# A change to a kernel

A Trainium2 kernel in raw Bass. Each change is traced through the code before it is run; then its result is given, and at the end why.

## The inputs

From the reference program:

~~~python
kernel_name = 'mk_adaln_ffn_d1_seqx_r4_637a3e'
_drawn_inputs = setup_inputs
def setup_inputs(seed: int=0):
    np.random.seed(seed)
    _w = jnp.asarray
    def _rec_inputs():
        import jax
        import jax.numpy as jnp
        _rk = jax.random.key(seed)
        x = -0.000125 + 0.9999 * jax.random.normal(jax.random.fold_in(_rk, 1), (32, 64, 256), jnp.float32)
        _lenS = 64 - jax.random.randint(jax.random.fold_in(_rk, 7), (32,), 0, max(1, 64 // 4) + 1, jnp.int32)
        _lenS2 = 64 - jax.random.randint(jax.random.fold_in(_rk, 8), (32,), 0, max(1, 64 // 4) + 1, jnp.int32)
        cond_1024 = jax.random.uniform(jax.random.fold_in(_rk, 11), (32, 256), jnp.float32, 0.0, 0.999927)
        return (x, cond_1024)
    x, cond_1024 = _rec_inputs()
    def _L0_cond_setup():
        import jax, jax.numpy as jnp
        import numpy as np
        DT = 0.001
        key = jax.random.key(seed)
        k1, k2 = jax.random.split(key)
        inputs = jax.random.normal(k1, (16, 512, 256), dtype=jnp.float32)
        initial_state = jax.random.uniform(k2, (16, 256), dtype=jnp.float32)
        return {'inputs': inputs, 'initial_state': initial_state}
    _L0_cond_all = _L0_cond_setup()
    _L0_cond_in = {k: v for k, v in _L0_cond_all.items() if k in ()}
    del _L0_cond_all
    def _L0_ffn_setup():
        import jax, jax.numpy as jnp
        import numpy as np
        HID, FFN, E, K = (256, 1024, 8, 2)
        CAP_FACTOR = 1.25
        key = jax.random.key(seed)
        k1, k2, k3, k4 = jax.random.split(key, 4)
        B, T = (4, 512)
        x = jax.random.normal(k1, (B, T, HID), dtype=jnp.float32)
        router_w = jax.random.normal(k2, (E, HID), dtype=jnp.float32) * 0.02
        w1 = jax.random.normal(k3, (E, HID, FFN), dtype=jnp.float32) * 0.02
        w2 = jax.random.normal(k4, (E, FFN, HID), dtype=jnp.float32) * 0.02
        return {'x': x, 'router_w': router_w, 'w1': w1, 'w2': w2}
    _L0_ffn_all = _L0_ffn_setup()
    _L0_ffn_in = {k: v for k, v in _L0_ffn_all.items() if k in ('router_w', 'w1', 'w2')}
    del _L0_ffn_all
    return {'x': x, 'cond_1024': cond_1024, 'L0_ffn_router_w': _L0_ffn_in['router_w'], 'L0_ffn_w1': _L0_ffn_in['w1'], 'L0_ffn_w2': _L0_ffn_in['w2']}
def setup_inputs(seed=0):
    import zlib
    import numpy as np
    out = dict(_drawn_inputs(seed))
    spreads = {}
    factors = {}
    for name, (base, spread) in spreads.items():
        noise = np.random.default_rng([zlib.crc32(name.encode()), seed]).standard_normal(out[name].shape)
        drawn = base * np.exp(spread * noise) if base else spread * noise
        out[name] = jnp.asarray(drawn.astype(out[name].dtype))
    for name, factor in factors.items():
        out[name] = (out[name] * factor).astype(out[name].dtype)
    return out
~~~

## The kernel

This version passes the check below. Parts that the changes do not touch are left out, as marked.

~~~python
from contextlib import ExitStack
import concourse.bass as bass
import numpy as np
from concourse import mybir
F32 = mybir.dt.float32
F32R = mybir.dt.float32r
BF16 = mybir.dt.bfloat16
I32 = mybir.dt.int32
U32 = mybir.dt.uint32
ALU = mybir.AluOpType
ACT = mybir.ActivationFunctionType
AX_X = mybir.AxisListType.X
P = 128
DT = np.float32(0.001)
SPIKE = float(np.float32(1.0) / DT)
TOP_K = 2
CAP_FACTOR = 1.25
HALF_ULP = 2.0 ** -25
RUN_MAX = 0.49
FAR = 4096.0
def adaln_ffn_kernel(nc, x, cond, router_w, w1, w2, out):
    B, T, H = x.shape
    E, _, FFN = w1.shape
    N = B * T
    TILES = N // P
    BPT = P // T
    KC = H // P
    FC = FFN // P
    CH = FC // 2
    CAP = max(1, int(CAP_FACTOR * N / E * TOP_K))
    ST = 2
    SLOTS = ST * P
    PAIRS = P
    HALF = PAIRS // 2
    EVENTS = P
    JM = 8
    D = E // 2
    MI = 3
    LIST = 2 * JM
    FINE = 2.0 ** -17
    X_MAX = RUN_MAX / (T * float(DT)) - 0.05
    WARM_START = 8
    WARM = (3, 3, 3, 3)
    WARM_MID = (2, 2, 2, 1, 1, 2)
    XG = TILES // 2
    GW = 2 * H
    x_tiles = x.rearrange("(j h) t c -> (h t) j c", h=BPT)
    out_tiles = out.rearrange("(j h) t c -> (h t) j c", h=BPT)
    out_rows = out.rearrange("b t c -> (b t) c")
    x_in_rows = x.rearrange("b t c -> (b t) c")
    w1_rows = w1.rearrange("e h f -> (e h) f")
    with ExitStack() as ctx:
        def sb(name, shape, dt=F32):
            return ctx.enter_context(nc.sbuf_tensor(name, shape, dt))
        def psum(name, shape, dt=F32):
            return ctx.enter_context(nc.psum_tensor(name, shape, dt))
        def sem(name):
            return ctx.enter_context(nc.semaphore(name))
        cum_seq = sb("cum_seq", [P, P])
        cum_tile = sb("cum_tile", [P, P], BF16)
        zone = sb("zone", [P, 3 * B - 2], BF16)
        zone_half = sb("zone_half", [P, 3 * B - 2], BF16)
        half_tri = sb("half_tri", [2 * B, 2, 2 * B])
        slot_from = sb("slot_from", [2 * B, SLOTS])
# ... lines 65 to 70 left out
        above = sb("above", [P, 1])
# ... lines 72 to 74 left out
        ident_b = sb("ident_b", [P, P], BF16)
        ident3 = sb("ident3", [3 * B, B], BF16)
        slot1 = sb("slot1", [P, SLOTS], BF16)
        slot_no = sb("slot_no", [P, ST])
        first_two = sb("first_two", [P, TOP_K * E])
        desc = sb("desc", [P, E])
        cond3 = sb("cond3", [3 * B, H])
        theta = sb("theta", [3 * B, H])
        theta_r = sb("theta_r", [3 * B, H])
        theta_mid = sb("theta_mid", [3 * B, H], BF16)
        theta3 = sb("theta3", [3 * B, H], BF16)
        in_range = sb("in_range", [3 * B, H])
        spread = sb("spread", [3 * B, B, T], BF16)
        router_rows = sb("router_rows", [E, H])
        routerT = sb("routerT", [P, KC, E])
        router_s = sb("router_s", [P, KC, E])
        router_r = sb("router_r", [P, KC, E])
        router3 = sb("router3", [P, 3, KC, E], BF16)
        x_sb = sb("x_sb", [P, TILES, H])
        RING = 4
        rate = sb("rate", [P, RING, 2, H])
        spare_sb = sb("spare_sb", [P, TILES, H])
        zero1 = sb("zero1", [P, 1])
        floors = sb("floors", [P, RING, 2, H], BF16)
        x_bound = sb("x_bound", [P, 1])
        x_over = sb("x_over", [P, TILES, H], BF16)
        found = sb("found", [B, LIST])
        rest = sb("rest", [B, H])
        lists = sb("lists", [B, 2 * LIST + 1], BF16)
        more_lists = sb("more_lists", [B, 2 * LIST], BF16)
        signs = sb("signs", [2 * B, H], BF16)
        events = sb("events", [2 * B, 1])
        levels = sb("levels", [2 * B, H], BF16)
        from_slot = sb("from_slot", [2 * B, SLOTS], BF16)
        batch_of = sb("batch_of", [2 * B, SLOTS], BF16)
        own = sb("own", [P, ST, LIST])
        picked = sb("picked", [P, ST, LIST + 1])
        level = sb("level", [P, ST])
        picked_more = sb("picked_more", [P, ST, 2, LIST])
        info = sb("info", [P, ST, 2], BF16)
        lead = sb("lead", [P, ST])
        lead_cum = sb("lead_cum", [P, ST, P], BF16)
        lead_ones = sb("lead_ones", [P, P], BF16)
# ... lines 118 to 143 left out
        PI = 4
# ... lines 145 to 168 left out
        NV = 1 + 1 + 2 + 2 * ST * E + ST * TOP_K
# ... lines 170 to 195 left out
        GQ = 4
        NQ = TILES // GQ
        V = 28
# ... lines 199 to 204 left out
        g_h = w1_got[:, :, :].rearrange("p d f -> p (d f)").rearrange("p (f n) -> p f n", f=FC)
        g_acc = x_sb
        bank = [psum(f"bank{i}", [P, 512]) for i in range(8)]
        consts = sem("consts")
        masks = sem("masks")
        ones_set = sem("ones_set")
        slot1_set = sem("slot1_set")
        cleared = sem("cleared")
        small_in = sem("small_in")
        x_in = [sem(f"x_in{i}") for i in range(XG)]
        w2_in = [sem(f"w2_in{i}") for i in range(E)]
        copied = sem("copied")
        vec = sem("vec")
        theta_set = sem("theta_set")
        theta_rest = sem("theta_rest")
        router_t = sem("router_t")
        router_out = sem("router_out")
        router3_set = sem("router3_set")
        rates = sem("rates")
        rests = sem("rests")
        zone_set = sem("zone_set")
        x_seen = sem("x_seen")
        cums = sem("cums")
        floored = sem("floored")
        signed = sem("signed")
        weighed = sem("weighed")
        events_set = sem("events_set")
        levels_set = sem("levels_set")
        offsets = sem("offsets")
        counts_set = sem("counts_set")
        more_set = sem("more_set")
        lists_set = sem("lists_set")
        fetched = sem("fetched")
        fetched_more = sem("fetched_more")
        level_rows = sem("level_rows")
        spiked = sem("spiked")
        turned_s = sem("turned_s")
        spikesT_out = sem("spikesT_out")
        spikesT_out2 = sem("spikesT_out2")
# ... lines 244 to 307 left out
        CUM = [bank[i] for i in (0, 1, 2, 6)]
# ... lines 309 to 312 left out
        list_ps = bank[5][:, 64:64 + ST * (2 * LIST + 1)].rearrange("p (t i) -> p t i", t=ST)
        more_ps = bank[7][:, 32:32 + ST * 2 * LIST].rearrange("p (t q i) -> p t q i", t=ST, q=2)
        levels_ps = [bank[k][:, 0:H] for k in (0, 3)]
        turned_ps = [bank[k][:, 0:KC * P].rearrange("p (k s) -> p k s", k=KC) for k in (1, 6)]
        lead_ps = bank[3][:, 0:ST]
        logit_s = bank[7][:, 0:ST * E].rearrange("p (t e) -> p t e", t=ST)
        rank_ps_s = bank[5][:, 0:ST * 2 * E].rearrange("p (t e) -> p t e", t=ST)
        place_ps = bank[4][:, 128:128 + ST * 2 * E].rearrange("p (t e) -> p t e", t=ST)
        pair_ps = bank[0][:, 32:32 + PI * D].rearrange("p (d i) -> p d i", d=D)
        verdict_ps = bank[6][0:1, 0:1]
        MAP = [bank[i][:, 0:MI] for i in (0, 1, 6, 7)]
        OUT = [bank[t][:, 0:H] for t in range(ST)]
        HID = [[bank[2], bank[3]], [bank[4], bank[5]]]
        Y = [bank[6][:, 0:H], bank[7][:, 0:H]]
        csum = bank[0][:, 0:KC * P].rearrange("p (k n) -> p k n", k=KC)
        logit = bank[1][:, 0:E]
        rank_ps = bank[2][:, 0:TOP_K * E]
        total_ps = bank[3][:, 0:TOP_K * E]
        block = ctx.enter_context(nc.Block())
        @block.sync
        def _(sp):
            sp.dma_start(cond3[0:B, :], cond).then_inc(small_in, 16)
            for g in range(XG):
                sp.dma_start(x_sb[:, 2 * g:2 * g + 2, :], x_tiles[:, 2 * g:2 * g + 2, :]).then_inc(x_in[g], 16)
            for e in range(E):
                if e == E - 2:
                    for d in range(D):
                        sp.wait_ge(w1_in[d], 16)
                sp.dma_start(w2_sb[:, e, :, :], w2[e].rearrange("(f p) c -> p f c", p=P)).then_inc(w2_in[e], 16)
            for g in range(XG):
                sp.wait_ge(x_in[g], 16)
            sp.dma_start(out_tiles, x_sb[:, :, :]).then_inc(copied, 16)
            sp.wait_ge(copied, 16)
            sp.wait_ge(verdict_set, 1)
            with sp.If(sp.value_load(verdict[0:1, 0:1]) != P * NV):
                sp.wait_ge(added, 16 * ST)
                with sp.Fori(0, TILES) as j:
                    sp.wait_ge(g_rates, j + 1)
                    sp.dma_start(g_x[:, :], x_tiles[:, bass.ds(j, 1), :].rearrange("p a c -> p (a c)")).then_inc(gx_in, 16)
                with sp.Fori(0, E // 2) as pair:
                    for side in range(2):
                        e = pair * 2 + side
                        sp.wait_ge(y_mm, pair * (2 * NQ) + 1)
                        sp.dma_start(g_w1[:, side, :, :], w1[bass.ds(e, 1), :, :].rearrange("e (k p) f -> p (e k) f", p=P)).then_inc(w_in[side], 16)
                        sp.dma_start(g_w2[:, side, :, :], w2[bass.ds(e, 1), :, :].rearrange("e (k p) c -> p (e k) c", p=P)).then_inc(w_in[side], 16)
                sp.wait_ge(y_add, E * NQ * GQ + 1)
                sp.dma_start(out_tiles, g_acc[:, :, :]).then_inc(out_done, 16)
                sp.wait_ge(out_done, 16)
            sp.wait_ge(added, 16 * ST)
        @block.gpsimd
        def _(pool):
            g = nc.gpsimd
            g.memset(ones_b[:, :], 1.0).then_inc(ones_set, 1)
            g.memset(ident3[:, :], 0.0).then_inc(consts, 1)
            g.memset(cum_seq[:, :], 1.0).then_inc(consts, 1)
            g.memset(cum_tile[:, :], 1.0).then_inc(consts, 1)
            g.memset(ident[:, :], 0.0).then_inc(consts, 1)
# ... lines 370 to 378 left out
            pool.wait_ge(consts, 6)
            g.memset(cum_seq[0:T, T:P], 0.0).then_inc(masks, 1)
            g.affine_select(out=ident[:, :], in_=ident[:, :], compare_op=ALU.not_equal, fill=1.0, base=0,
                            pattern=[[-1, P]], channel_multiplier=1).then_inc(masks, 1)
            def numbers(out, pattern, base=0, step=0):
                return g.iota(out, pattern, base=base, channel_multiplier=step,
                              allow_small_or_imprecise_dtypes=True)
            numbers(channel_row[:, :], [[1, H]]).then_inc(consts, 1)
            g.memset(below[:, :], -0.5).then_inc(masks, 1)
            g.memset(above[:, :], 2.0 ** -60).then_inc(masks, 1)
            pool.wait_ge(consts, 7)
            g.tensor_scalar(fine_row[:, :], channel_row[:, :], FINE, 0.0, ALU.mult, ALU.add).then_inc(masks, 1)
            g.memset(middle_row[:, :], float(T // 2)).then_inc(masks, 1)
            g.memset(half_tri[:, :, :], 0.5).then_inc(consts, 1)
            numbers(slot1[:, :], [[1, SLOTS]], 1).then_inc(slot1_set, 1)
# ... lines 394 to 419 left out
            g.memset(ev_info[:, :, 0:E:2, 1], -FAR).then_inc(masks, 1)
            g.memset(ev_info[:, :, 1:E:2, 1], float(H) - FAR).then_inc(masks, 1)
            pool.wait_ge(consts, 10)
            g.memset(odd_from[:, 1:E:2], HALF / P / 2).then_inc(masks, 1)
# ... lines 424 to 428 left out
            g.indirect_dma_start(
                out=x_rows[:, 0, :], out_offset=None, in_=x_in_rows[:, :],
                in_offset=bass.IndirectOffsetOnAxis(ap=far_index[:, 0:1], axis=0),
                bounds_check=N - 1, oob_is_err=False, compute_op=ALU.bypass).then_inc(far_in, 16)
            pool.wait_ge(counts_set, 1)
            g.tensor_tensor(more_lists[:, 0:LIST], found[:, :], lists[:, 0:LIST], ALU.subtract).then_inc(more_set, 1)
            pool.wait_ge(info_set, 1)
            g.tensor_scalar(ev_info[:, :, :, 0], info[:, :, 0].unsqueeze(2).to_broadcast([P, ST, E]), 1.0 / FINE, 1.0,
                            ALU.mult, ALU.add).then_inc(channels_set, 1)
            def gather(d):
                pool.wait_ge(cleared, d + 1)
                pool.wait_ge(indexed, d + 1)
                g.indirect_dma_start(
                    out=w1_got[:, d, :], out_offset=None, in_=w1_rows[:, :],
                    in_offset=bass.IndirectOffsetOnAxis(ap=w1_index[:, d:d + 1], axis=0),
                    bounds_check=E * H - 1, oob_is_err=False, compute_op=ALU.bypass).then_inc(w1_in[d], 16)
            for d in range(D):
                gather(d)
# ... lines 447 to 449 left out
            for t in range(ST):
                g.indirect_dma_start(
                    out=x_rows[:, t, :], out_offset=None, in_=x_in_rows[:, :],
                    in_offset=bass.IndirectOffsetOnAxis(ap=out_index[:, t:t + 1], axis=0),
                    bounds_check=N - 1, oob_is_err=False, compute_op=ALU.bypass).then_inc(rows_in, 16)
            pool.wait_ge(copied, 16)
            for t in range(ST):
                pool.wait_ge(out_set, t + 1)
                g.indirect_dma_start(
                    out=out_rows[:, :], out_offset=bass.IndirectOffsetOnAxis(ap=out_index[:, t:t + 1], axis=0),
                    in_=ffn_out[:, t, :], in_offset=None, bounds_check=N - 1, oob_is_err=False,
                    compute_op=ALU.bypass).then_inc(added, 16)
            pool.wait_ge(added, 16 * ST)
        MASKS = 30
        @block.tensor
        def _(pe):
            def keep_warm(n):
                for _ in range(n):
                    nc.tensor.matmul(bank[2][:, 0:4 * P], ones_b[:, :],
                                     ones_b[:, :].unsqueeze(1).to_broadcast([P, 4, P]), start=True, stop=True)
            def cumulate(g):
                if g >= len(CUM):
                    pe.wait_ge(floored, g - len(CUM) + 1)
                pe.wait_ge(rates, g + 1)
                nc.tensor.matmul(CUM[g % 4][:, 0:GW], cum_seq[:, :], rate[:, g % RING, :, :].rearrange("p j c -> p (j c)"),
                                 start=True, stop=False)
                pe.wait_ge(theta_set, 2)
                for i in range(2):
                    j = 2 * g + i
                    mm = nc.tensor.matmul(CUM[g % 4][:, i * H:(i + 1) * H],
                                          spread[:, BPT * j:BPT * (j + 1), :].rearrange("k b t -> k (b t)"),
                                          theta3[:, :], start=False, stop=(i == 1))
                mm.then_inc(cums, 1)
            def weigh(g):
                pe.wait_ge(floored, g + 1)
                part = zone
                for i in range(2):
                    at = B - 2 - BPT * (2 * g + i)
                    mm = nc.tensor.matmul(q2_ps, part[:, at:at + 2 * B], floors[:, g % RING, i, :],
                                          start=False, stop=(g == XG - 1 and i == 1))
                mm.then_inc(weighed, 1)
            pe.wait_ge(ones_set, 1)
            keep_warm(WARM_START)
            pe.wait_ge(few_in, 16)
            pe.wait_ge(masks, 5)
            for k in range(KC):
                mm = nc.tensor.transpose(bank[5][:, k * E:(k + 1) * E], router_rows[:, k * P:(k + 1) * P], ident[0:E, 0:E])
            mm.then_inc(router_t, 1)
            keep_warm(3)
            for g in range(XG):
                cumulate(g)
                if g == 0:
                    pe.wait_ge(masks, MASKS)
                    pe.wait_ge(zone_set, 2 * BPT)
                    nc.tensor.matmul(q2_ps, ones_b[0:1, 0:2 * B], fine_row[:, :], start=True, stop=False)
                    nc.tensor.matmul(q2_ps, ones_b[0:1, 0:2 * B], middle_row[:, :], start=False, stop=False)
                if g:
                    weigh(g - 1)
            weigh(XG - 1)
            keep_warm(WARM_MID[0])
            pe.wait_ge(events_set, 1)
# ... lines 511 to 534 left out
            nc.tensor.matmul(lead_ps[:, 1:2], cum_tile[:, :], info[:, 1, 1:2], start=True, stop=False)
            nc.tensor.matmul(lead_ps[:, 1:2], ones_b[:, :], info[:, 0, 1:2], start=False, stop=True).then_inc(lead_counts, 1)
            pe.wait_ge(router3_set, 1)
            for t in range(ST):
                pe.wait_ge((spikesT_out, spikesT_out2)[t], 1)
# ... lines 540 to 567 left out
            def make_map(d):
                n = 0
                if d == 0:
                    pe.wait_ge(channels_set, 1)
                    pe.wait_ge(pairs_set, 1)
                for e in (2 * d, 2 * d + 1):
                    pe.wait_ge(maps_set, e + 1)
                    for t in range(ST):
                        mm = nc.tensor.matmul(MAP[d], ev_lane[:, t, e, :], ev_info[:, t, e, :],
                                              start=(n == 0), stop=(n == 2 * ST - 1))
                        n += 1
                mm.then_inc(mapped, 1)
            def take_pairs():
                pe.wait_ge(info_set2, 1)
                pe.wait_ge(pairs_mapped, E)
                for d in range(D):
                    for side in range(2):
                        at = slice(side * HALF, (side + 1) * HALF)
                        for t in range(ST):
                            mm = nc.tensor.matmul(pair_ps[at, d, :], pair_map[:, t, 2 * d + side, :], pair_info[:, t, :, 2 * d + side],
                                                  start=(t == 0), stop=(t == ST - 1))
                mm.then_inc(pair_mm, 1)
            def hidden(d):
                pe.wait_ge(w1_in[d], 16)
                pe.wait_ge(map_out, d + 1)
                for half in range(2):
                    if d >= 2:
                        pe.wait_ge(h_done, 2 * (d - 2) + half + 1)
                    for i in range(CH):
                        f = half * CH + i
                        mm = nc.tensor.matmul(HID[d % 2][half][:, i * PAIRS:(i + 1) * PAIRS],
                                              w1_got[:, d, f * P:(f + 1) * P], ev_pair[:, d, :], start=True, stop=True)
                    mm.then_inc(h_ready, 1)
# ... lines 601 to 614 left out
            def combine(d):
                pe.wait_ge(paired, d + 1)
                if d == D - 1:
                    pe.wait_ge(y_set, d + 1)
                    for t in range(ST):
                        nc.tensor.matmul(OUT[t], to_out[:, d, t * P:(t + 1) * P].bitcast(F32), y[:, d % 2, :],
                                         start=False, stop=True).then_inc(combined, 1)
                else:
                    pe.wait_ge(y_hi_set, d + 1)
                    pe.wait_ge(y_lo_set, d + 1)
                    for t in range(ST):
                        nc.tensor.matmul(OUT[t], to_out[:, d, t * P:(t + 1) * P], y_hi[:, d % 2, :], start=(d == 0), stop=False)
                        nc.tensor.matmul(OUT[t], to_out[:, d, t * P:(t + 1) * P], y_lo[:, d % 2, :],
                                         start=False, stop=False).then_inc(combined, 1)
            for d in range(D):
                make_map(d)
# ... lines 631 to 683 left out
                            pe.wait_ge(y_add, step * GQ + 1)
                            for s in range(GQ):
                                for f in range(FC):
                                    mm = nc.tensor.matmul(bank[2 + s][:, 0:H], g_h[:, f, s * P:(s + 1) * P], g_w2[:, side, f, :],
                                                          start=(f == 0), stop=(f == FC - 1))
                            mm.then_inc(y_mm, 1)
        @block.scalar
        def _(act):
            for i in range(1, 3):
                act.dma_start(cond3[i * B:(i + 1) * B, :], cond).then_inc(small_in, 16)
            act.dma_start(router_rows[:, :], router_w).then_inc(few_in, 16)
            def clear_got(d):
                nc.scalar.copy(w1_got[:, d, :], zero1[:, 0:1].to_broadcast([P, FFN])).then_inc(cleared, 1)
            act.wait_ge(warm_set, 2)
            clear_got(0)
            clear_got(1)
            act.wait_ge(theta_rest, 1)
            nc.scalar.copy(theta3[B:2 * B, :], theta_r[B:2 * B, :]).then_inc(theta_set, 1)
            for g in range(XG):
                act.wait_ge(x_in[g], 16)
                if g >= RING:
                    act.wait_ge(cums, g - RING + 1)
                nc.scalar.activation(rate[:, g % RING, :, :].rearrange("p j c -> p (j c)"),
                                     x_sb[:, 2 * g:2 * g + 2, :].rearrange("p j c -> p (j c)"),
                                     ACT.Relu, scale=float(DT)).then_inc(rates, 1)
            act.wait_ge(masks, MASKS)
            nc.scalar.activation(warm[:, 1:2], warm[:, 0:1], ACT.Exp).then_inc(warmed, 1)
            act.wait_ge(weighed, XG)
            nc.scalar.activation(signs[B:2 * B, :], q_act_ps, ACT.Sign, bias=below[B:2 * B, 0:1],
                                 accum_out=events[B:2 * B, 0:1]).then_inc(events_set, 1)
            nc.scalar.activation(levels[B:2 * B, :], q_act_ps, ACT.Copy, bias=1.0).then_inc(levels_set, 1)
            def gelu(d):
                if d >= 2:
                    act.wait_ge(y_ready, d - 1)
                for half in range(2):
                    act.wait_ge(h_ready, 2 * d + half + 1)
                    nc.scalar.activation(hT[:, d % 2, half * CH:(half + 1) * CH, :].rearrange("p f n -> p (f n)"),
                                         HID[d % 2][half][:, 0:CH * PAIRS], ACT.Gelu, scale=SPIKE).then_inc(h_done, 1)
            act.wait_ge(turned_s, 1)
            nc.scalar.copy(spikesT[:, :, 0:P], turned_ps[0]).then_inc(spikesT_out, 1)
            act.wait_ge(lead_set, 1)
            for t in range(ST):
                nc.scalar.activation(lead_cum[:, t, :], cum_tile[:, :], ACT.Copy, scale=lead[:, t:t + 1]).then_inc(lead_mats, 1)
            nc.scalar.activation(lead_ones[:, :], ones_b[:, :], ACT.Copy, scale=lead[:, 0:1]).then_inc(lead_mats, 1)
            act.wait_ge(inactive_set, 2)
            for t in range(ST):
                nc.scalar.activation(limit[:, t, :], first_two[:, :], ACT.Identity, scale=inactive[:, t:t + 1],
                                     bias=room_left[:, t:t + 1]).then_inc(limit_set, 1)
            act.wait_ge(placed_set, 1)
            nc.scalar.copy(ev_info[:, :, :, 2], placed_at[:, :, 0, :]).then_inc(pairs_set, 1)
            clear_got(2)
            clear_got(3)
            act.wait_ge(shift_set, 1)
            nc.scalar.activation(expo[:, :, :], shifted[:, :, :], ACT.Exp).then_inc(exps, 1)
            act.wait_ge(warmed, 1)
            nc.scalar.activation(warm[:, 2:3], warm[:, 0:1], ACT.Gelu).then_inc(warmed, 1)
            for g in range(XG):
                act.wait_ge(x_in[g], 16)
            nc.scalar.activation(x_over[:, :, :].rearrange("p j c -> p (j c)"), x_sb[:, :, :].rearrange("p j c -> p (j c)"),
                                 ACT.Relu, bias=x_bound[:, 0:1], accum_out=faults[:, 0:1]).then_inc(x_seen, 1)
            def round_y(d):
                act.wait_ge(y_set, d + 1)
                if d >= 2:
                    act.wait_ge(combined, ST * (d - 1))
                nc.scalar.copy(y_hi[:, d % 2, :], y[:, d % 2, :]).then_inc(y_hi_set, 1)
            for d in range(D):
                gelu(d)
                if d >= 1:
                    round_y(d - 1)
            act.wait_ge(verdict_set, 1)
            with act.If(act.value_load(verdict[0:1, 0:1]) != P * NV):
                act.wait_ge(added, 16 * ST)
                act.sem_inc(h_act, 1)
                with act.Fori(0, TILES) as j:
                    act.wait_ge(g_max, j + 1)
                    nc.scalar.activation(g_e[:, :], logit, ACT.Exp, bias=g_one[:, 1:2]).then_inc(g_exps, 1)
                with act.Fori(0, E * NQ) as step:
                    for f in range(FC):
                        act.wait_ge(h_mm, step * FC + f + 1)
                        if f == 0:
                            act.wait_ge(y_mm, step + 1)
                        nc.scalar.activation(g_h[:, f, :], bank[f % 2][:, 0:GQ * P], ACT.Gelu).then_inc(h_act, 1)
        @block.vector
        def _(dve):
            v = nc.vector
            steps = [0]
            def link(ins):
                steps[0] += 1
                ins.then_inc(vec, 1)
                dve.wait_ge(vec, steps[0])
            def loose(ins):
                steps[0] += 1
                ins.then_inc(vec, 1)
            v.memset(warm[:, 0:1], 0.0).then_inc(warm_set, 1)
            v.memset(zero1[:, :], 0.0).then_inc(warm_set, 1)
            loose(v.memset(carry_f[:, :], 1.0))
            loose(v.memset(zone[:, :], 0.0))
            loose(v.memset(zone_half[:, :], 0.0))
            dve.wait_ge(vec, steps[0])
            for row, col in ((0, B - 2), (T, B - 1)):
                v.memset(zone[row:row + T, col:col + B + 1:B], 1.0).then_inc(zone_set, 1)
                v.memset(zone_half[row:row + T, col:col + B + 1:B], 0.5).then_inc(zone_set, 1)
            dve.wait_ge(masks, 3)
            loose(v.tensor_copy(spread[:, :, :], ident3[:, :].unsqueeze(2).to_broadcast([3 * B, B, T])))
            dve.wait_ge(small_in, 3 * 16)
            link(v.tensor_scalar(theta[:, :], cond3[:, :], -1.0, HALF_ULP, ALU.add, ALU.add))
            link(v.tensor_copy(theta3[:, :], theta[:, :]))
            steps[0] += 1
            v.tensor_tensor(theta_r[:, :], theta[:, :], theta3[:, :], ALU.subtract).then_inc(vec, 1)
            dve.wait_ge(vec, steps[0])
            v.tensor_copy(theta_mid[2 * B:, :], theta_r[2 * B:, :]).then_inc(theta_rest, 1)
            dve.wait_ge(theta_rest, 1)
            v.tensor_tensor(theta3[2 * B:, :], theta_r[2 * B:, :], theta_mid[2 * B:, :], ALU.subtract).then_inc(theta_set, 1)
            dve.wait_ge(router_t, 1)
            v.tensor_copy(routerT[:, :, :], bank[5][:, 0:KC * E].rearrange("p (k e) -> p k e", k=KC)).then_inc(router_out, 1)
            for g in range(XG):
                dve.wait_ge(cums, g + 1)
                if g >= RING:
                    dve.wait_ge(weighed, g - RING + 1)
                v.tensor_scalar(floors[:, g % RING, :, :].rearrange("p j c -> p (j c)"), CUM[g % 4][:, 0:GW],
                                0.0, -0.5, ALU.is_ge, ALU.add).then_inc(floored, 1)
                dve.wait_ge(vec, steps[0])
                if g == 0:
                    dve.wait_ge(router_out, 1)
                    loose(v.tensor_scalar(router_s[:, :, :], routerT[:, :, :], SPIKE, None, ALU.mult))
                if g == 1:
                    loose(v.tensor_copy(router3[:, 0, :, :], router_s[:, :, :]))
                if g == 2:
                    loose(v.tensor_tensor(router_r[:, :, :], router_s[:, :, :], router3[:, 0, :, :], ALU.subtract))
                if g == 3:
                    loose(v.tensor_copy(router3[:, 1, :, :], router_r[:, :, :]))
                if g == 4:
                    v.tensor_tensor(router3[:, 2, :, :], router_r[:, :, :], router3[:, 1, :, :], ALU.subtract).then_inc(router3_set, 1)
            dve.wait_ge(weighed, XG)
            link(v.max(found[:, 0:JM], q_ps))
            link(v.match_replace(rest[:, :], found[:, 0:JM], q_ps, -1.0))
            link(v.max(found[:, JM:LIST], rest[:, :]))
            v.tensor_copy(lists[:, 0:LIST], found[:, :]).then_inc(counts_set, 1)
            dve.wait_ge(masks, MASKS)
            dve.wait_ge(counts_set, 1)
            v.tensor_tensor(more_lists[:, LIST + 1:2 * LIST], lists[:, 1:LIST], lists[:, 0:LIST - 1], ALU.is_lt).then_inc(more_set, 1)
            dve.wait_ge(offsets, 1)
            link(v.tensor_scalar(from_slot[:, :], slot_from[:, :], offset_ps[:, 0:1], None, ALU.is_gt))
            v.tensor_scalar(lists[:, LIST:2 * LIST], list_no[:, :], offset_ps[0:B, 0:1], None, ALU.add)
            v.scalar_tensor_tensor(batch_of[:, :], slot_to[:, :], offset_ps[:, 1:2], from_slot[:, :], ALU.is_le, ALU.mult).then_inc(lists_set, 1)
            loose(v.tensor_tensor(faults[0:B, 2:3], offset_ps[0:B, 1:2], slot_to[0:B, SLOTS - 1:SLOTS], ALU.subtract))
            loose(v.tensor_scalar(faults[B:2 * B, 3:4], events[B:2 * B, 0:1], 0.5, float(H // 2 - LIST), ALU.mult, ALU.add))
            dve.wait_ge(fetched, 1)
            link(v.tensor_tensor(own[:, :, :], list_ps[:, :, LIST:2 * LIST], slot_no[:, :].unsqueeze(2).to_broadcast([P, ST, LIST]),
                                 ALU.is_equal))
            link(v.tensor_tensor(picked[:, :, 0:LIST], list_ps[:, :, 0:LIST], own[:, :, :], ALU.mult))
            link(v.tensor_reduce(level[:, :], picked[:, :, :], AX_X, ALU.add))
            for t in range(ST):
                dve.wait_ge(level_rows, t + 1)
                v.tensor_scalar(spikes[:, t, :], levels_ps[t], level[:, t:t + 1], None, ALU.is_equal).then_inc(spiked, 1)
            dve.wait_ge(fetched_more, 1)
            link(v.tensor_tensor(picked_more[:, :, :, :], more_ps, own[:, :, :].unsqueeze(2).to_broadcast([P, ST, 2, LIST]), ALU.mult))
            with nc.allow_low_precision("one term of a row is not zero, and it has at most eight bits"):
                v.tensor_reduce(info[:, :, :], picked_more[:, :, :, :], AX_X, ALU.add).then_inc(info_set, 1)
# ... lines 843 to 847 left out
            dve.wait_ge(lead_counts, 1)
            v.scalar_tensor_tensor(inactive[:, :], lead_ps, -1.0, token_no[:, :], ALU.add, ALU.subtract).then_inc(inactive_set, 1)
            link(v.tensor_scalar(unused[:, :], list_ps[:, :, 2 * LIST], 0.0, FAR, ALU.is_equal, ALU.mult))
            v.tensor_scalar(room_left[:, :], unused[:, :], -1.0, float(CAP + 1), ALU.mult, ALU.add).then_inc(inactive_set, 1)
            dve.wait_ge(logits, 1)
            for t in range(ST):
                loose(v.max(best[:, t, :], logit_s[:, t, :]))
            dve.wait_ge(vec, steps[0])
            v.tensor_tensor(chosen[:, :, :].rearrange("p t (k e) -> p t k e", k=TOP_K),
                            logit_s.unsqueeze(2).to_broadcast([P, ST, TOP_K, E]),
                            best[:, :, 0:TOP_K].unsqueeze(3).to_broadcast([P, ST, TOP_K, E]), ALU.is_equal).then_inc(chose, 1)
            dve.wait_ge(limit_set, ST)
            dve.wait_ge(chose, 1)
            loose(v.tensor_tensor(limit_c[:, :, :], limit[:, :, :], chosen[:, :, :], ALU.mult))
            dve.wait_ge(ranked, 1)
            dve.wait_ge(vec, steps[0])
            link(v.tensor_tensor(kept[:, :, :], rank_ps_s, limit_c[:, :, :], ALU.is_lt))
            v.tensor_tensor(routed[:, :, :], kept[:, :, 0:E], kept[:, :, E:2 * E], ALU.add).then_inc(routes, 1)
            dve.wait_ge(placed, 1)
            dve.wait_ge(routes, 1)
            v.tensor_tensor(placed_at[:, :, :, :], place_ps.rearrange("p t (q e) -> p t q e", q=2),
                            routed[:, :, :].unsqueeze(2).to_broadcast([P, ST, 2, E]), ALU.mult).then_inc(placed_set, 1)
            dve.wait_ge(placed_set, 1)
            def make_lanes(e):
                for t in range(ST):
                    ins = v.tensor_scalar(ev_lane[:, t, e, :], slot1[:, 0:EVENTS], placed_at[:, t, 1, e:e + 1], None, ALU.is_equal)
                ins.then_inc(maps_set, 1)
            def make_index(d):
                dve.wait_ge(mapped, d + 1)
                link(v.tensor_copy(map_got[:, d, :], MAP[d]))
                v.scalar_tensor_tensor(w1_index[:, d:d + 1], map_got[:, d, 0:1], 2 * d * H - 1 + FAR, map_got[:, d, 1:2],
                                       ALU.add, ALU.add).then_inc(indexed, 1)
            def pair_events(d):
                v.tensor_scalar(ev_pair[:, d, :], slot1[:, 0:PAIRS], map_got[:, d, 2:3], None, ALU.is_equal).then_inc(map_out, 1)
            def take_y(d):
                dve.wait_ge(y_ready, d + 1)
                if d >= 2:
                    dve.wait_ge(combined, ST * (d - 1))
                v.tensor_scalar(y[:, d % 2, :], Y[d % 2], pair_gate[:, d:d + 1], None, ALU.mult).then_inc(y_set, 1)
            def rest_y(d):
                dve.wait_ge(y_hi_set, d + 1)
                v.tensor_tensor(y_lo[:, d % 2, :], y[:, d % 2, :], y_hi[:, d % 2, :], ALU.subtract).then_inc(y_lo_set, 1)
            make_lanes(0)
            make_lanes(1)
# ... lines 892 to 895 left out
            v.tensor_tensor(shifted[:, :, :], best[:, :, 0:TOP_K], best[:, :, 0].unsqueeze(2).to_broadcast([P, ST, TOP_K]),
                            ALU.subtract).then_inc(shift_set, 1)
            pair_events(0)
            make_lanes(4)
# ... lines 900 to 916 left out
            for k, (dst, gate) in enumerate(((gates_a, gate1), (gates_b, gate2))):
                loose(v.tensor_tensor(dst[:, :, :], kept[:, :, k * E:(k + 1) * E],
                                      gate[:, :].unsqueeze(2).to_broadcast([P, ST, E]), ALU.mult))
            dve.wait_ge(vec, steps[0])
            link(v.tensor_tensor(gates[:, :, :], gates_a[:, :, :], gates_b[:, :, :], ALU.add))
            link(v.tensor_copy(pair_info[:, :, 0, :], gates[:, :, :]))
            link(v.tensor_tensor(gates_r[:, :, :], gates[:, :, :], pair_info[:, :, 0, :], ALU.subtract))
            link(v.tensor_copy(pair_info[:, :, 1, :], gates_r[:, :, :]))
            loose(v.scalar_tensor_tensor(pair_info[:, :, 3, :], slot_no[:, :].unsqueeze(2).to_broadcast([P, ST, E]), 1.0,
                                         lead[:, :].unsqueeze(2).to_broadcast([P, ST, E]), ALU.add, ALU.mult))
            v.tensor_tensor(pair_info[:, :, 2, :], gates_r[:, :, :], pair_info[:, :, 1, :], ALU.subtract).then_inc(info_set2, 1)
            for e in range(E):
                for t in range(ST):
# ... lines 930 to 937 left out
            for d in range(D):
                v.tensor_scalar(to_out[:, d, :], slot1[:, :], pairs[:, d, 3:4], None, ALU.is_equal).then_inc(paired, 1)
            rest_y(0)
            C = 1
# ... lines 942 to 959 left out
            dve.wait_ge(x_seen, 1)
            dve.wait_ge(vec, steps[0])
            take_y(1)
            rest_y(1)
# ... lines 964 to 976 left out
            with dve.If(dve.value_load(verdict[0:1, 0:1]) != P * NV):
# ... lines 978 to 982 left out
                def set_up(ins):
                    setup[0] += 1
                    ins.then_inc(turned_out, 1)
                    dve.wait_ge(turned_out, setup[0])
# ... lines 987 to 992 left out
                with dve.Fori(0, TILES) as j:
                    done = [0]
                    def link(ins):
                        done[0] += 1
                        ins.then_inc(g_vec, 1)
                        dve.wait_ge(g_vec, j * V + done[0])
                    one = lambda n: g_one[:, n:n + 1]
                    dve.wait_ge(gx_in, j * 16 + 16)
                    v.tensor_scalar(g_rate[:, :], g_x[:, :], 0.0, float(DT), ALU.max, ALU.mult).then_inc(g_rates, 1)
                    dve.wait_ge(g_cums, j + 1)
                    for k in range(KC):
# ... lines 1004 to 1013 left out
                    for k in range(KC):
                        link(v.tensor_tensor(spk[:, k * BPT:(k + 1) * BPT, 0], fl[:, k * BPT:(k + 1) * BPT, 0],
                                                     floor_stateT[:, k, bass.ds(j * BPT, BPT)], ALU.subtract))
                    v.tensor_scalar(g_xt[:, :, :], g_sp[:, :, :], SPIKE, None, ALU.mult).then_inc(g_xts, 1)
                    dve.wait_ge(g_xts, j + 1)
                    link(v.tensor_copy(g_XT[:, :, bass.ds(j * P, P)], g_xt[:, :, :]))
                    dve.wait_ge(g_logits, j + 1)
                    link(v.tensor_reduce(one(0), logit, AX_X, ALU.max))
                    v.tensor_scalar(one(1), one(0), -1.0, None, ALU.mult).then_inc(g_max, 1)
                    dve.wait_ge(g_exps, j + 1)
                    link(v.tensor_reduce(one(2), g_e[:, :], AX_X, ALU.max))
# ... lines 1025 to 1030 left out
                    link(v.tensor_reduce(one(5), g_key[:, :], AX_X, ALU.max))
                    v.tensor_scalar(g_oh[:, E:2 * E], desc[:, :], one(5), None, ALU.is_equal).then_inc(g_hot, 1)
                    link(v.tensor_tensor(one(6), one(2), one(4), ALU.add))
                    link(v.reciprocal(one(7), one(6)))
# ... lines 1035 to 1056 left out
_INS = ["x", "cond_1024", "L0_ffn_router_w", "L0_ffn_w1", "L0_ffn_w2"]
_OUTS = [((32, 64, 256), "float32")]
def kernel(**inputs):
# ... lines 1060 to 1065 left out
    for name in _INS:
        a = _np.ascontiguousarray(inputs[name])
        arrays[f"in_{name}_dram"] = a
        args.append(nc.dram_tensor(f"in_{name}_dram", a.shape, _mybir.dt.from_np(a.dtype), kind="ExternalInput").ap())
    for i, (shape, dtype) in enumerate(_OUTS):
        dt = _mybir.dt.from_np(_np.dtype(dtype))
        args.append(nc.dram_tensor(f"out_{i}_dram", shape, dt, kind="ExternalOutput").ap())
# ... lines 1073 to 1076 left out
~~~

## The check

Each version is built for the chip and then run in the instruction-level simulator with its race detector on. The run must end, and the outputs must be finite and agree with the reference within bounds. A version can fail by a data race, a semaphore race, a deadlock, NaN or inf, wrong values, a read of memory that it has not written, or a refusal by the build. The simulator fills memory that was never written with NaN and refuses most reads of bytes that still belong to an earlier tile. The race detector takes semaphore waits and drains, with what follows from them, as order. Queue order serves between TensorE's matmuls and transposes, except in the row-tile case below; on another engine it does not order a compute instruction's write after an earlier compute instruction's read, whatever the distance. It also counts as data races, when nothing orders them, two engines on one PSUM bank and 32-partition quadrant, reads included; two matmuls from different row tiles of one tiling mode into one bank and quadrant; and two Pool instructions in which different Q7 cores both read or both write the same 16 partitions, the cores being counted from each operand's start partition. A wait on an engine's compute instruction covers its earlier compute instructions. Most reads of SBUF or PSUM bytes last written under another tensor's name are refused, padding included.

## Change 1, to the kernel above

~~~diff
--- before.py
+++ after.py
@@ -43,6 +43,8 @@
     WARM = (3, 3, 3, 3)
     WARM_MID = (2, 2, 2, 1, 1, 2)
     XG = TILES // 2
+    SIGN_GROUPS = (1, 3, 5)
+    PLAIN_GROUPS = tuple(g for g in range(XG) if g not in SIGN_GROUPS)
     GW = 2 * H
     x_tiles = x.rearrange("(j h) t c -> (h t) j c", h=BPT)
     out_tiles = out.rearrange("(j h) t c -> (h t) j c", h=BPT)
@@ -96,6 +98,9 @@
         spare_sb = sb("spare_sb", [P, TILES, H])
         zero1 = sb("zero1", [P, 1])
         floors = sb("floors", [P, RING, 2, H], BF16)
+        cum_r = sb("cum_r", [P, P], F32R)
+        x_hi = sb("x_hi", [P, RING, 2, H], F32R)
+        x_lo = sb("x_lo", [P, RING, 2, H], F32R)
         x_bound = sb("x_bound", [P, 1])
         x_over = sb("x_over", [P, TILES, H], BF16)
         found = sb("found", [B, LIST])
@@ -222,6 +227,7 @@
         router3_set = sem("router3_set")
         rates = sem("rates")
         rests = sem("rests")
+        cum_r_set = sem("cum_r_set")
         zone_set = sem("zone_set")
         x_seen = sem("x_seen")
         cums = sem("cums")
@@ -328,6 +334,11 @@
         logit = bank[1][:, 0:E]
         rank_ps = bank[2][:, 0:TOP_K * E]
         total_ps = bank[3][:, 0:TOP_K * E]
+        def wait_floors(engine, g):
+            if g in SIGN_GROUPS:
+                engine.wait_ge(signed, SIGN_GROUPS.index(g) + 1)
+            else:
+                engine.wait_ge(floored, PLAIN_GROUPS.index(g) + 1)
         block = ctx.enter_context(nc.Block())
         @block.sync
         def _(sp):
@@ -469,10 +480,14 @@
                                      ones_b[:, :].unsqueeze(1).to_broadcast([P, 4, P]), start=True, stop=True)
             def cumulate(g):
                 if g >= len(CUM):
-                    pe.wait_ge(floored, g - len(CUM) + 1)
+                    wait_floors(pe, g - len(CUM))
+                pe.wait_ge(cum_r_set, 1)
                 pe.wait_ge(rates, g + 1)
-                nc.tensor.matmul(CUM[g % 4][:, 0:GW], cum_seq[:, :], rate[:, g % RING, :, :].rearrange("p j c -> p (j c)"),
+                nc.tensor.matmul(CUM[g % 4][:, 0:GW], cum_r[:, :], x_hi[:, g % RING, :, :].rearrange("p j c -> p (j c)"),
                                  start=True, stop=False)
+                pe.wait_ge(rests, g + 1)
+                nc.tensor.matmul(CUM[g % 4][:, 0:GW], cum_r[:, :], x_lo[:, g % RING, :, :].rearrange("p j c -> p (j c)"),
+                                 start=False, stop=False)
                 pe.wait_ge(theta_set, 2)
                 for i in range(2):
                     j = 2 * g + i
@@ -481,8 +496,8 @@
                                           theta3[:, :], start=False, stop=(i == 1))
                 mm.then_inc(cums, 1)
             def weigh(g):
-                pe.wait_ge(floored, g + 1)
-                part = zone
+                wait_floors(pe, g)
+                part = zone_half if g in SIGN_GROUPS else zone
                 for i in range(2):
                     at = B - 2 - BPT * (2 * g + i)
                     mm = nc.tensor.matmul(q2_ps, part[:, at:at + 2 * B], floors[:, g % RING, i, :],
@@ -699,14 +714,27 @@
             clear_got(1)
             act.wait_ge(theta_rest, 1)
             nc.scalar.copy(theta3[B:2 * B, :], theta_r[B:2 * B, :]).then_inc(theta_set, 1)
-            for g in range(XG):
+            act.wait_ge(masks, 5)
+            nc.scalar.copy(cum_r[:, :], cum_seq[:, :]).then_inc(cum_r_set, 1)
+            def take_rates(g):
                 act.wait_ge(x_in[g], 16)
                 if g >= RING:
                     act.wait_ge(cums, g - RING + 1)
-                nc.scalar.activation(rate[:, g % RING, :, :].rearrange("p j c -> p (j c)"),
-                                     x_sb[:, 2 * g:2 * g + 2, :].rearrange("p j c -> p (j c)"),
-                                     ACT.Relu, scale=float(DT)).then_inc(rates, 1)
+                nc.scalar.activation(x_hi[:, g % RING, :, :].rearrange("p j c -> p (j c)"),
+                                     x_sb[:, 2 * g:2 * g + 2, :].rearrange("p j c -> p (j c)"), ACT.Relu).then_inc(rates, 1)
+            def sign_floors(g):
+                act.wait_ge(cums, g + 1)
+                if g >= RING:
+                    act.wait_ge(weighed, g - RING + 1)
+                nc.scalar.activation(floors[:, g % RING, :, :].rearrange("p j c -> p (j c)"), CUM[g % 4][:, 0:GW],
+                                     ACT.Sign, bias=above[:, 0:1]).then_inc(signed, 1)
+            take_rates(0)
+            take_rates(1)
             act.wait_ge(masks, MASKS)
+            for g in range(2, XG):
+                take_rates(g)
+                if g - 1 in SIGN_GROUPS:
+                    sign_floors(g - 1)
             nc.scalar.activation(warm[:, 1:2], warm[:, 0:1], ACT.Exp).then_inc(warmed, 1)
             act.wait_ge(weighed, XG)
             nc.scalar.activation(signs[B:2 * B, :], q_act_ps, ACT.Sign, bias=below[B:2 * B, 0:1],
@@ -784,7 +812,7 @@
                 v.memset(zone[row:row + T, col:col + B + 1:B], 1.0).then_inc(zone_set, 1)
                 v.memset(zone_half[row:row + T, col:col + B + 1:B], 0.5).then_inc(zone_set, 1)
             dve.wait_ge(masks, 3)
-            loose(v.tensor_copy(spread[:, :, :], ident3[:, :].unsqueeze(2).to_broadcast([3 * B, B, T])))
+            loose(v.tensor_scalar(spread[:, :, :], ident3[:, :].unsqueeze(2).to_broadcast([3 * B, B, T]), SPIKE, None, ALU.mult))
             dve.wait_ge(small_in, 3 * 16)
             link(v.tensor_scalar(theta[:, :], cond3[:, :], -1.0, HALF_ULP, ALU.add, ALU.add))
             link(v.tensor_copy(theta3[:, :], theta[:, :]))
@@ -794,26 +822,27 @@
             v.tensor_copy(theta_mid[2 * B:, :], theta_r[2 * B:, :]).then_inc(theta_rest, 1)
             dve.wait_ge(theta_rest, 1)
             v.tensor_tensor(theta3[2 * B:, :], theta_r[2 * B:, :], theta_mid[2 * B:, :], ALU.subtract).then_inc(theta_set, 1)
+            def take_rests(g):
+                dve.wait_ge(rates, g + 1)
+                if g >= RING:
+                    dve.wait_ge(cums, g - RING + 1)
+                v.scalar_tensor_tensor(x_lo[:, g % RING, :, :].rearrange("p j c -> p (j c)"),
+                                       x_sb[:, 2 * g:2 * g + 2, :].rearrange("p j c -> p (j c)"), 0.0,
+                                       x_hi[:, g % RING, :, :].rearrange("p j c -> p (j c)"),
+                                       ALU.max, ALU.subtract).then_inc(rests, 1)
+            take_rests(0)
+            take_rests(1)
             dve.wait_ge(router_t, 1)
             v.tensor_copy(routerT[:, :, :], bank[5][:, 0:KC * E].rearrange("p (k e) -> p k e", k=KC)).then_inc(router_out, 1)
             for g in range(XG):
-                dve.wait_ge(cums, g + 1)
-                if g >= RING:
-                    dve.wait_ge(weighed, g - RING + 1)
-                v.tensor_scalar(floors[:, g % RING, :, :].rearrange("p j c -> p (j c)"), CUM[g % 4][:, 0:GW],
-                                0.0, -0.5, ALU.is_ge, ALU.add).then_inc(floored, 1)
-                dve.wait_ge(vec, steps[0])
-                if g == 0:
-                    dve.wait_ge(router_out, 1)
-                    loose(v.tensor_scalar(router_s[:, :, :], routerT[:, :, :], SPIKE, None, ALU.mult))
-                if g == 1:
-                    loose(v.tensor_copy(router3[:, 0, :, :], router_s[:, :, :]))
-                if g == 2:
-                    loose(v.tensor_tensor(router_r[:, :, :], router_s[:, :, :], router3[:, 0, :, :], ALU.subtract))
-                if g == 3:
-                    loose(v.tensor_copy(router3[:, 1, :, :], router_r[:, :, :]))
-                if g == 4:
-                    v.tensor_tensor(router3[:, 2, :, :], router_r[:, :, :], router3[:, 1, :, :], ALU.subtract).then_inc(router3_set, 1)
+                if g not in SIGN_GROUPS:
+                    dve.wait_ge(cums, g + 1)
+                    if g >= RING:
+                        dve.wait_ge(weighed, g - RING + 1)
+                    v.tensor_scalar(floors[:, g % RING, :, :].rearrange("p j c -> p (j c)"), CUM[g % 4][:, 0:GW],
+                                    0.0, -0.5, ALU.is_ge, ALU.add).then_inc(floored, 1)
+                if g + 2 < XG:
+                    take_rests(g + 2)
             dve.wait_ge(weighed, XG)
             link(v.max(found[:, 0:JM], q_ps))
             link(v.match_replace(rest[:, :], found[:, 0:JM], q_ps, -1.0))
~~~

### Trace

1. The diff in order, without judgement.
   - Constants: `SIGN_GROUPS = (1, 3, 5)`, and `PLAIN_GROUPS` holds the other groups. With N = 2048 and TILES = 16, XG = 8, so the plain groups are 0, 2, 4, 6, 7.
   - New buffers: `cum_r` [128,128], `x_hi` and `x_lo` [128,4,2,256], all F32R. New semaphore: `cum_r_set`.
   - Helper `wait_floors`: waits on `signed` or `floored` by group.
   - PE `cumulate`: the product from `rate` becomes two, from `x_hi` and `x_lo`, with waits on `cum_r_set` and `rests`. It writes banks 0, 1, 2, 6.
   - PE `weigh`: `zone_half` for the sign groups.
   - ACT: copy to `cum_r`, `take_rates` writes `x_hi`, `sign_floors` writes `floors` and increments `signed`.
   - DVE: `spread` is scaled by SPIKE.
   - DVE: `take_rests` is added, the floor loop is restricted to plain groups, and the five-step router block with its waits is dropped.

2. Space. `x_hi` and `x_lo` take 4·2·256·4 = 8192 bytes each per partition and `cum_r` takes 512, so growth is 16896 bytes. `rate` stays allocated though `cumulate` no longer reads it. Many buffer declarations are left out, so no total can be formed.

3. Is `cum_r` made from a finished `cum_seq`? Pool writes `g.memset(cum_seq[:, :], 1.0)`, waits `consts` 6, then issues `g.memset(cum_seq[0:T, T:P], 0.0).then_inc(masks, 1)`. ACT waits `masks` 5. That is the same threshold PE used before its first `cumulate`. The fifth increment among the printed ones is `fine_row`'s, after the corner memset; lines 370 to 378 are left out, so the earlier count is partly unseen. In the check's order, a wait on an engine's compute instruction covers its earlier compute instructions. PE waits `cum_r_set` 1 before reading `cum_r`. `above` and `zone_half` have their own waits: ACT waits `masks` MASKS before the first `sign_floors`, and PE waits `zone_set` 2·BPT = 4, which equals the 2·2 increments, before the first `weigh`.

4. Arithmetic of the split. The old sum was DT·relu(x) plus theta. The new sum is relu(x) plus 1000·theta. 1000 has seven significant bits, so `spread` in BF16 holds SPIKE exactly. `x_lo` = max(x, 0) − `x_hi`, which restores what the F32R rounding dropped. Scaling both sides keeps the comparison with zero. A plain group stores −0.5 or 0.5. A sign group stores Sign(v + 2^-60), which is −1 or 1, and `zone_half` supplies 0.5, so the products agree. At v = 0 the bias gives 1, matching `is_ge`.

5. Operands. The F32R stationary and moving operands are both F32R, with 512 output columns filling one 2 KiB bank. In `take_rests` both tensor inputs are in SBUF and start at partition 0, so no quadrant mismatch arises. ACT reads PSUM and writes BF16 to SBUF in `sign_floors`. The group on each CUM bank opens with start=True on `x_hi` over all 512 columns; the rest accumulate with start=False.

6. Ring reuse of `x_hi` and `x_lo`. `take_rates(4)` overwrites slot 0 after `cums` 1, whose increment follows the group 0 matmuls. Does it also follow DVE's read of `x_hi` slot 0? `cums` 1 comes after PE's `rests` 1, and `rests` 1 is incremented by the DVE reader. That closes it. `take_rests(4)` waits `cums` 1 and `rates` 5. The last trip, `take_rests(7)`, waits `rates` 8 and `cums` 4, on slot 3.

7. Ring reuse of `floors` and the CUM banks. `cumulate(4)` waits `floored` 1 (group 0). `cumulate(5)` waits `signed` 1 (group 1), `cumulate(6)` waits `floored` 2 (group 2), `cumulate(7)` waits `signed` 2 (group 3). `floors` slot 1 is rewritten by ACT for group 5 after `weighed` 2. DVE rewrites slot 3 for group 7 after `weighed` 4, and weigh(3) itself waits `signed` 2. These close.

8. Do the three engines wait on each other in a circle inside the loop?
   - First: ACT rates 0 and 1, DVE rests 0 and 1, PE `cumulate(0)` and `cumulate(1)`. DVE at g = 0 waits `cums` 1, writes floors, takes rests 2.
   - Middle: ACT at g = 4 needs `cums` 1. `sign_floors(3)` needs `cums` 4, so `rests` 4, taken by DVE at g = 1, which needs only `rates` 4, given before.
   - Last: `sign_floors(5)` needs `cums` 6, so `rests` 6 (DVE g = 3, `rates` 6) and `weighed` 2. Then ACT gives `rates` 8, DVE at g = 5 takes rests 7, PE runs `cumulate(7)`. No cycle is found, and `weighed` reaches 8.

9. The removed DVE block. Its lines were `dve.wait_ge(vec, steps[0])`, the wait on `router_out` 1, and the writers of `router_s`, `router3[:, 0]`, `router_r`, `router3[:, 1]` and `router3[:, 2]`. The final one was `v.tensor_tensor(router3[:, 2, :, :], ...).then_inc(router3_set, 1)`. The dropped `vec` wait had protected `spread` at most, and the `link` on `theta` already waits past that step, so that part closes.

10. Who now supplies `router3_set`? The added side of the diff holds no increment of it and no write of `router3`. `take_rests` increments `rests`, and the loop increments `floored`. The other printed uses are the declaration and PE's `pe.wait_ge(router3_set, 1)`, right after the `lead_counts` matmul. Left-out lines are unchanged from the passing version. There PE needs only a value of 1, which the removed final step supplied; a further early increment in them would have let PE read `router3` before its third part was complete. The semaphore therefore stays at 0.

11. Following the stall. PE stops at `router3_set` before the loop over `spikesT_out`, so it never issues the logit products. DVE stops at `dve.wait_ge(logits, 1)`. `placed_set` is then never incremented, so ACT stops at its wait for it, and Pool's `gather(0)` stops at `indexed` 1. SP stops at `w1_in[0]`, before loading `w2[E-2]`. Nothing can release the chain.

12. Is anything met before that? Up to this wait PE has used only buffers traced above. `router3` would be unwritten memory if read, but the read lies behind the wait that never passes. The only competing outcome is a space refusal, whose total cannot be formed. The forecast is a hang, certain on every schedule, caused by the lost increment of `router3_set`.

Verdict before the run: it deadlocks (chance of passing: 3 in 100).

### Result

The version deadlocked.

~~~text
DeadlockException: Deadlock detected!
simulate(): machine quiescent with 14 timeline(s) still parked — deadlock:
  The program has branches, so an instruction said to be still to come may never run.
  Core 0: PE is stuck at I-394 (EventSemaphore, just before kernel.py:556): router3_set (Sem128) is 0 and must be >= 1. Nothing found on this core adds to it.
  Core 0: DVE is stuck at I-1168 (Max, kernel.py:883): logits (Sem159) is 0 and must be >= 1. PE I-407 (Matmult, kernel.py:556) would add 1, but comes 12 instructions after I-394, where PE is stu
~~~

## Trying a fix

Steps 9 to 11 found it: PE at I-394 sees `router3_set` at 0, needing 1, and DVE at I-1168 lacks `logits`, due from PE's I-407. The message is cut there. The repair must restore the ordered writers and their increment; the `g` loop still fits.

~~~diff
--- before.py
+++ after.py
@@ -844,4 +844,16 @@
                 if g + 2 < XG:
                     take_rests(g + 2)
+                dve.wait_ge(vec, steps[0])
+                if g == 0:
+                    dve.wait_ge(router_out, 1)
+                    loose(v.tensor_scalar(router_s[:, :, :], routerT[:, :, :], SPIKE, None, ALU.mult))
+                if g == 1:
+                    loose(v.tensor_copy(router3[:, 0, :, :], router_s[:, :, :]))
+                if g == 2:
+                    loose(v.tensor_tensor(router_r[:, :, :], router_s[:, :, :], router3[:, 0, :, :], ALU.subtract))
+                if g == 3:
+                    loose(v.tensor_copy(router3[:, 1, :, :], router_r[:, :, :]))
+                if g == 4:
+                    v.tensor_tensor(router3[:, 2, :, :], router_r[:, :, :], router3[:, 1, :, :], ALU.subtract).then_inc(router3_set, 1)
             dve.wait_ge(weighed, XG)
             link(v.max(found[:, 0:JM], q_ps))
~~~

The five steps run on trips 0 to 4, in every trip whether plain or sign. Each waits through `vec` for the step before it, and the fifth gives `router3_set` 1. The added waits concern only earlier DVE work, so no circle arises and no space is added. The remaining risk lies behind the old stall: wrong values from the F32R split or the sign floors, which that run never compared with the reference. Chance of passing: 88 in 100.

The patched version passed the check.

The run confirms that restoring the router block ends the stall, and that the values of the F32R split and the sign floors, still in doubt in the forecast, meet the check; the patched version was not run on a chip. The patch cures the fault: `router3` is written again before its semaphore rises. It keeps the whole split and gives up only the dropping of the block, with no order beyond the first kernel's.

## Why change 1 failed

The deciding rule is that a wait needs an increment that will come; it follows from the code and the message. Before the change, the router block interleaved in the floor loop supplied both the data and the increment. The Trainium skill's page on debugging hangs lists an unsatisfiable set of semaphore waits as a cause of kernel hangs, so a chip would hang too (not run).

The trace in hindsight. Step 10 decided it by asking who still increments `router3_set`; the message confirms steps 10 and 11 for PE and DVE. The stops of ACT, Pool and SP in step 11 follow from the code but are not named in the printed message.

Step 9 is false in "The dropped `vec` wait had protected `spread` at most". In the first kernel it also ordered the router chain: the `router_s` write at g = 0 before its read at g = 1, and likewise the writes of g = 1, 2 and 3 before the reads that follow.

Step 4 is false in "`spread` in BF16 holds SPIKE exactly". `SPIKE` is the float32 quotient of 1 and float32(0.001), which is about 999.99994, and BF16 rounds it to 1000. The difference is harmless for the check, since the patched version keeps that line and passes.

Step 12 is false in "Up to this wait PE has used only buffers traced above". PE has also read `router_rows` in the transposes, and `cum_tile` and `info` in the `lead_ps` products, and no step traces these; the change leaves those lines as they were, and the run reached the wait on `router3_set`.

The patched version settles for the check the space doubt of step 2 and the values and ordering of steps 3 to 8. Step 3's mask count and step 10's remark on further increments touched left-out lines.

To carry over. When a rewritten loop drops side work interleaved in it, list each semaphore the removed lines incremented and each buffer they wrote, and find a remaining producer for every wait and read still in the code, on any engine.
